# A change to a kernel

A Trainium2 kernel in Tile for eight cores. Each change is traced through the code before it is run; then its result is given, and at the end why.

## The inputs

From the reference program:

~~~python
kernel_name = 'mk_conv_preact_d2_conv_nhwc192_93ac73'
~~~

The reference program's inputs, by name, type and shape, before any split over the cores:

~~~text
x: bfloat16 [32, 56, 56, 192]
L0_conv_qkv_weight: bfloat16 [576, 192]
L0_conv_qkv_bias: bfloat16 [576]
L0_conv_proj_weight: bfloat16 [192, 192]
L0_conv_proj_bias: bfloat16 [192]
L0_conv_rel_bias_table: bfloat16 [169, 6]
L1_conv_Wv: bfloat16 [192, 192]
L1_conv_Wa: bfloat16 [192, 486]
L1_conv_ba: bfloat16 [486]
L1_conv_Wp: bfloat16 [192, 192]
L1_conv_bp: bfloat16 [192]
~~~

## The kernel

This version passes the check below. Parts that the changes do not touch are left out, as marked.

~~~python
from contextlib import nullcontext
import numpy as np
import ml_dtypes
import concourse.bass as bass
from concourse import mybir
from concourse.libnrt import PhysicalAddress
from concourse.replica_groups import get_dma_mask_from_physical
BF = mybir.dt.bfloat16
F32 = mybir.dt.float32
ALU = mybir.AluOpType
ACTF = mybir.ActivationFunctionType
AX = mybir.AxisListType
NIMG = 4
HW = 56
T = HW * HW
C = 192
SC = 32 ** -0.5
PIT = 60
PP = 58
def input_shard_spec():
    return {"x": (("core_a", "core_b", "hbm"), None, None, None)}
def _consts():
# ... lines 23 to 27 left out
    def g(a, b):
        same = (a[:, None] // 6 == b[None, :] // 6) & (a[:, None] >= 0) & (b[None, :] >= 0)
        return same.astype(np.float32) / 6.0
# ... lines 31 to 38 left out
    qq = (q >= 4).astype(int)
    def mask(row, col):
        reg = row * rr * 2 + col * qq
        return np.where(reg[:, None] != reg[None, :], -100.0, 0.0)
    def pair(a, b):
        out = np.zeros((128, 49), np.float32)
        out[0:49] = a
        out[64:113] = b
        return out
# ... lines 48 to 54 left out
    return c
def _ap(t, dims, off=0, p0=0):
    base = t.ap
    return bass.AP(t.tensor, t.offset + p0 * base[0][0] + off, dims)
def _compute(tc, ins, loc, nimg=NIMG, exchange=None):
    nc = tc.nc
    PE, DVE, ACT, POOL, SP = nc.tensor, nc.vector, nc.scalar, nc.gpsimd, nc.sync
    x = ins["x"].rearrange("b h w c -> b (h w) c")
    cs = {k: nc.inline_tensor(v, name="k_" + k) for k, v in _consts().items()}
    adram = nc.dram_tensor("adram", [nimg * 784, 1026], BF)
    with tc.sbuf_pool(name="res", bufs=1) as res, tc.sbuf_pool(name="w3", bufs=2) as w3:
        xT1 = res.tile([128, nimg, T], BF, name="xT1")
        xT2 = res.tile([128, nimg, T], BF, name="xT2")
        ident = res.tile([128, 128], BF, name="ident")
        gn = res.tile([128, 512], F32, name="gn")
        abd = [res.tile([128, 16, 756], BF, name=f"abd{i}") for i in range(2)]
        c0cm = tc.sbuf_pool(name="c0", bufs=1)
        c0 = c0cm.__enter__()
        wT1 = c0.tile([128, 576], BF, name="wT1")
        wT2 = c0.tile([128, 576], BF, name="wT2")
        pT1 = c0.tile([128, 192], BF, name="pT1")
        pT2 = c0.tile([128, 192], BF, name="pT2")
        pT1b = c0.tile([128, 128], BF, name="pT1b")
        pT2b = c0.tile([128, 128], BF, name="pT2b")
        sel = c0.tile([128, 98], BF, name="sel")
        msk = c0.tile([128, 245], BF, name="msk")
        tab1 = c0.tile([128, 6], BF, name="tab1")
        tab2 = c0.tile([128, 6], BF, name="tab2")
        bcol = c0.tile([128, 8], BF, name="bcol")
        wl = c0.tile([128, 486], BF, name="wl")
        wl2 = c0.tile([128, 486], BF, name="wl2")
        wa1 = res.tile([128, 486], BF, name="wa1")
        wa2 = res.tile([128, 486], BF, name="wa2")
        wv1 = res.tile([128, 192], BF, name="wv1")
        wv2 = res.tile([128, 192], BF, name="wv2")
        wp1 = res.tile([128, 192], BF, name="wp1")
        wp2 = res.tile([128, 192], BF, name="wp2")
        pbias = c0.tile([128, 2], F32, name="pbias")
        bias = res.tile([128, 6, 49], BF, name="bias")
        expB = res.tile([128, 6, 49], BF, name="expB")
        bqk = c0.tile([128, 4], F32, name="bqk")
# ... lines 96 to 98 left out
        def load_first():
# ... lines 100 to 116 left out
            ACT.dma_start(out=sel[:], in_=cs["sel"][:, :])
            def col(j, src, lo, n, p0=0):
                POOL.dma_start(out=bcol[p0:p0 + n, j:j + 1], in_=src[lo:lo + n].unsqueeze(1))
            for j in range(4):
                col(j, qb, 96 * j, 96)
# ... lines 122 to 142 left out
        def perms():
            def perm(dst, src, mul):
                DVE.tensor_scalar(out=dst.rearrange("p (q h) -> p q h", q=9),
                                  in0=src.rearrange("p (h q) -> p q h", q=9),
                                  scalar1=mul, scalar2=None, op0=ALU.mult)
            return [lambda: perm(wa1[:], wl[:], 0.25), lambda: perm(wa2[64:128], wl2[64:128], 0.25),
                    lambda: perm(wa2[0:1], wl2[0:1], 1.0)]
        pnames = {}
        def psp_name(psp):
            return pnames[id(psp)]
        def gn_pieces(stp, psp, src1, src2, res_, eps=1e-5, E=POOL):
            st = stp.tile([128, 2, 7, 6], F32, name="bnst")
            ag = stp.tile([128, 2, 2], F32, name="bnag")
            out, hold = [], []
            def s1(k):
                DVE.bn_stats(out=st[:, 0, k, :], in_=src1[:, 448 * k:448 * k + 448])
            def s2(k):
                DVE.bn_stats(out=st[64:128, 1, k, :], in_=src2[64:128, 448 * k:448 * k + 448])
            def both(k):
                s1(k)
                s2(k)
            if E is DVE:
                out += [lambda k=k, f=f: f(k) for f in (s1, s2) for k in range(7)]
            else:
                out += [lambda k=k: both(k) for k in range(7)]
            def final():
                DVE.memset(ag[0:64, 1, :], 0.0)
                DVE.bn_aggr(out=ag[:, 0, :], in_=st[:, 0])
                DVE.bn_aggr(out=ag[64:128, 1, :], in_=st[64:128, 1])
                m2 = stp.tile([128, 2, 1], F32, name="m2")
                DVE.tensor_tensor(out=m2[:], in0=ag[:, :, 0:1], in1=ag[:, :, 0:1], op=ALU.mult)
                DVE.tensor_tensor(out=ag[:, :, 1:2], in0=ag[:, :, 1:2], in1=m2[:], op=ALU.add)
                hold.append(m2)
            def final1():
                ps = psp.tile([128, 512], F32, name=psp_name(psp))
                PE.matmul(ps[:, 0:2], gn[:, 0:128], ag[:, 0, :], start=True, stop=False)
                PE.matmul(ps[:, 0:2], gn[:, 128:256], ag[:, 1, :], start=False, stop=True)
                PE.matmul(ps[:, 2:4], gn[:, 256:384], ag[:, 0, :], start=True, stop=False)
                PE.matmul(ps[:, 2:4], gn[:, 384:512], ag[:, 1, :], start=False, stop=True)
                hold.append(ps)
            def final2():
                m2, ps = hold
                mv = stp.tile([128, 2, 2], F32, name="mv")
                DVE.tensor_copy(mv[:].rearrange("p a b -> p (a b)"), ps[:, 0:4])
                sb = res_[0] if res_ else stp.tile([128, 2, 2], F32, name="sb")
                vr = stp.tile([128, 2, 1], F32, name="vr")
                mean, y = mv[:, :, 0:1], sb[:, :, 0:1]
                E.tensor_tensor(out=m2[:], in0=mean, in1=mean, op=ALU.mult)
                E.tensor_tensor(out=vr[:], in0=mv[:, :, 1:2], in1=m2[:], op=ALU.subtract)
                E.tensor_scalar(out=vr[:], in0=vr[:], scalar1=0.0, scalar2=eps, op0=ALU.max, op1=ALU.add)
                hold.extend([sb, vr, mean, y])
                if not res_:
                    res_.append(sb)
            def final3():
                m2, _, sb, vr, mean, y = hold
                I32 = mybir.dt.int32
                DVE.tensor_scalar(out=y.bitcast(I32), in0=vr[:].bitcast(I32), scalar1=1, scalar2=None,
                                  op0=ALU.logical_shift_right)
                DVE.tensor_scalar(out=y.bitcast(I32), in0=y.bitcast(I32), scalar1=-1, scalar2=0x5f3759df,
                                  op0=ALU.mult, op1=ALU.add)
                for _ in range(3):
                    E.tensor_tensor(out=m2[:], in0=y, in1=y, op=ALU.mult)
                    E.tensor_tensor(out=m2[:], in0=m2[:], in1=vr[:], op=ALU.mult)
                    E.tensor_scalar(out=m2[:], in0=m2[:], scalar1=-0.5, scalar2=1.5, op0=ALU.mult, op1=ALU.add)
                    E.tensor_tensor(out=y, in0=y, in1=m2[:], op=ALU.mult)
                E.tensor_tensor(out=m2[:], in0=mean, in1=y, op=ALU.mult)
                E.tensor_scalar(out=sb[:, :, 1:2], in0=m2[:], scalar1=-1.0, scalar2=None, op0=ALU.mult)
            out.append((final, final1, final2, final3))
            return out
        xp1s = [res.tile([128, 57, PP], BF, name=f"xp1_{i}") for i in range(2)]
        xp2s = [res.tile([128, 57, PP], BF, name=f"xp2_{i}") for i in range(2)]
        pl1s = [res.tile([128, 784], BF, name=f"pl1_{i}") for i in range(2)]
        pl2s = [res.tile([128, 784], BF, name=f"pl2_{i}") for i in range(2)]
        ptmp = res.tile([128, 14, 56], F32, name="ptmp")
        gn2 = {b: [res.tile([128, 2, 2], F32, name=f"gn2_{b}")] for b in range(nimg)}
        def prep_stats(b, psp):
            return gn_pieces(w3, psp, xT1[:, b, :], xT2[:, b, :], gn2[b])
        def prep_norm(b):
            xp1, xp2, pl1, pl2 = xp1s[b % 2], xp2s[b % 2], pl1s[b % 2], pl2s[b % 2]
            r = gn2[b]
            out = []
            def norm(j, h):
                sb, xp, xt = r[0], (xp1, xp2)[j], (xT1, xT2)[j]
                img = xt[:, b, :].rearrange("p (r c) -> p r c", r=56)[:, 28 * h:28 * h + 28]
                DVE.tensor_scalar(out=xp[:, 1 + 28 * h:29 + 28 * h, 2:58], in0=img, scalar1=sb[:, j, 0:1],
                                  scalar2=sb[:, j, 1:2], op0=ALU.mult, op1=ALU.add)
            def pool(j, h, step):
                xp, pl, sl = ((xp1, pl1, slice(0, 128)), (xp2, pl2, slice(64, 128)))[j]
                t = ptmp[sl]
                if step == 0:
                    POOL.tensor_tensor(out=t, in0=xp[sl, 1 + 28 * h:29 + 28 * h:2, 2:58],
                                       in1=xp[sl, 2 + 28 * h:29 + 28 * h:2, 2:58], op=ALU.add)
                    return
                POOL.tensor_tensor(out=pl[sl, 392 * h:392 * h + 392].rearrange("p (i j) -> p i j", i=14),
                                   in0=t[:, :, 0:56:2], in1=t[:, :, 1:56:2], op=ALU.add)
            for h in range(2):
                out += [[lambda j=j, h=h: norm(j, h)] + [lambda j=j, h=h, k=k: pool(j, h, k) for k in range(2)]
                        for j in range(2)]
            return out
        def weights(b, g, psp):
            pl1, pl2 = pl1s[b % 2], pl2s[b % 2]
            hold = []
            def first():
                L = psp.tile([128, 512], F32, name=psp_name(psp))
                hold.append(L)
                Lo = L[0:112, 0:486]
                PE.matmul(Lo, pl1[:, 112 * g:112 * g + 112], wa1[:], start=True, stop=False, skip_group_check=True)
                PE.matmul(Lo, pl2[:, 112 * g:112 * g + 112], wa2[:], start=False, stop=False, skip_group_check=True)
                nm = w3.tile([128, 54], BF, name="nm")
                hold.append(nm)
                DVE.tensor_reduce(out=nm[0:112], in_=Lo.rearrange("p (q h) -> p h q", q=9), axis=AX.X, op=ALU.max,
                                  negate=True)
            def second():
# ... lines 256 to 259 left out
                e = w3.tile([128, 486], BF, name="e")
                ACT.activation(e[0:112], Lo, ACTF.Exp, scale=SC)
                hold.append(e)
                s4 = w3.tile([128, 216], F32, name="s4")
                POOL.tensor_tensor(out=s4[0:112], in0=e[0:112, 0:216], in1=e[0:112, 216:432], op=ALU.add)
                POOL.tensor_tensor(out=s4[0:112, 0:108], in0=s4[0:112, 0:108], in1=s4[0:112, 108:216], op=ALU.add)
                rs = w3.tile([128, 54], F32, name="rs")
# ... lines 267 to 269 left out
            def third():
                e, rs = hold[2:]
                rb = w3.tile([128, 54], F32, name="rb")
                DVE.reciprocal(out=rb[0:112], in_=rs[0:112])
                an = w3.tile([128, 486], BF, name="an")
                DVE.tensor_tensor(out=an[0:112].rearrange("p (q h) -> p q h", q=9),
                                   in0=e[0:112].rearrange("p (q h) -> p q h", q=9),
                                   in1=_ap(rb[:], [[54, 112], [0, 9], [1, 54]]), op=ALU.mult)
                r0 = b * 784 + 112 * g
                SP.dma_start(out=bass.AP(adram[:, :].tensor, r0 * 1026, [[1026, 112], [108, 9], [1, 54]]),
                             in_=an[0:112].rearrange("p (q c) -> p q c", q=9))
            return first, second, third
        def weights_all(b, psp):
            return [weights(b, g, psp) for g in range(7)]
        def begin(f):
            if isinstance(f, tuple):
                f[0]()
                return list(f[1:])
            f()
            return []
        def run_all(fs):
            for f in fs:
                for g in begin(f):
                    g()
        As = {}
        def abd_load(b, g0, g1):
            k = 2 if g0 == 4 else (b + (g0 == 2)) % 2
            A = abd[k]
            nt = 8 * (g1 - g0)
            for n in range(0, 14, 2):
                off = (b * 784 + 112 * g0 + n) * 1026
                src = bass.AP(adram[:, :].tensor, off, [[108, 18], [14 * 1026, nt], [1, 108]])
                SP.dma_start(out=A[9 * n:9 * n + 18, 0:nt, 54 * n:54 * n + 108], in_=src)
            for g in range(g0, g1):
                As[(b, g)] = (A, 8 * (g - g0), (16, 16, 8)[k] * 756)
        NCH = nimg * 8
        zall = res.tile([128, NCH * 24], F32, name="zall")
        ENG = {mybir.EngineType.PE, mybir.EngineType.DVE, mybir.EngineType.Activation, mybir.EngineType.Pool}
        def layer0(safe):
# ... lines 309 to 315 left out
            ):
                NB = 2
                pnames[id(psO)] = "O"
                xns = [[a1.tile([128, T + 16], BF, name=f"xn{j}_{i}") for j in range(2)] for i in range(2)]
                qks = [a1.tile([96, 4, 408], BF, name=f"qk_{i}") for i in range(NB)]
                vts = [a1.tile([128, 4, 6, 33], BF, name=f"vt_{i}") for i in range(3)]
                Ps = [a1.tile([128, 1192], BF, name=f"P_{i}") for i in range(NB)]
                def gn_apply(b, E=POOL):
                    r = []
                    *stats, fin = gn_pieces(a2, psO, xT1[:, b, :], xT2[:, b, :], r, E=E)
                    xns_ = xns[b % 2]
                    ps_, is_ = T + 16, nimg * T
                    def norm(E, j, o, i):
                        sb = r[0]
                        if E is ACT:
                            ACT.activation(_ap(xns_[j][:], *o), _ap((xT1, xT2)[j][:, b, :], *i), ACTF.Identity,
                                           scale=sb[:, j, 0:1], bias=sb[:, j, 1:2])
                        else:
                            E.tensor_scalar(out=_ap(xns_[j][:], *o), in0=_ap((xT1, xT2)[j][:, b, :], *i),
                                            scalar1=sb[:, j, 0:1], scalar2=sb[:, j, 1:2], op0=ALU.mult, op1=ALU.add)
                    def wrap(Es):
                        for j in range(2):
                            norm(Es[j], j, ([[ps_, 128], [392, 7], [7, 7], [1, 4]], 343),
                                 ([[is_, 128], [392, 7], [56, 7], [1, 4]], 56 * 3 + 52))
                            norm(Es[j], j, ([[ps_, 128], [392, 7], [7, 7], [1, 3]], 343 + 4),
                                 ([[is_, 128], [392, 7], [56, 7], [1, 3]], 56 * 3))
                    def row(wi, Es):
                        for j in range(2):
                            for (ra, rb, u) in ([(0, 7, 7 * wi + 3)] if wi < 7 else [(0, 4, 52), (4, 7, 0)]):
                                n = rb - ra
                                norm(Es[j], j, ([[ps_, 128], [7, n], [49, 7], [1, 7]], 392 * wi + 7 * ra),
                                     ([[is_, 128], [56, n], [7, 7], [1, 7]], 56 * u + 3))
                                if wi == 7:
                                    norm(Es[j], j, ([[ps_, 128], [7, n], [1, 4]], 392 * wi + 343 + 7 * ra),
                                         ([[is_, 128], [56, n], [1, 4]], 56 * u + 52))
                                    norm(Es[j], j, ([[ps_, 128], [7, n], [1, 3]], 392 * wi + 343 + 7 * ra + 4),
                                         ([[is_, 128], [56, n], [1, 3]], 56 * u))
                    return stats, fin, wrap, [lambda Es=(ACT, POOL), wi=wi: row(wi, Es) for wi in range(8)]
# ... lines 354 to 362 left out
                if not safe:
# ... lines 364 to 375 left out
                    bps = psM.tile([128, 512], F32, name="mm")
# ... lines 377 to 379 left out
                    pps = psM.tile([128, 512], F32, name="mm")
# ... lines 381 to 383 left out
                    PE.matmul(pps[:, 1:2], pT2b[:], bcol[:, 5:6], start=False, stop=True)
                    def setup():
                        bview = bps[0:49, 0:294].rearrange("p (n a j) -> p j a n", a=2, j=3)
                        for p0 in (0, 64):
                            DVE.tensor_copy(bias[p0:p0 + 49].rearrange("p (j a) n -> p j a n", a=2), bview)
                        DVE.tensor_tensor(out=pbias[:], in0=pps[:, 0:2], in1=bcol[:, 6:8], op=ALU.add)
                        ACT.activation(expB[:], bias[:], ACTF.Exp)
                else:
                    for b in range(nimg):
                        for t in range(28):
                            xr = a2.tile([128, 192], BF, name="xr")
                            SP.dma_start(out=xr[0:112], in_=x[b, 112 * t:112 * t + 112, :])
                            for j, xt in enumerate((xT1, xT2)):
                                ps = psM.tile([128, 512], F32, name="mm")
                                PE.matmul(ps[:, 0:112], xr[0:112, 64 * j:64 * j + 128], ident[0:112, 0:112], start=True, stop=True)
                                DVE.tensor_copy(xt[:, b, 112 * t:112 * t + 112], ps[:, 0:112])
                    biasT = a1.tile([128, 6, 49], BF, name="biasT")
                    DVE.memset(biasT[:], 0.0)
                    ps = psM.tile([128, 512], F32, name="mm")
                    for p0 in (0, 64):
                        for h in range(6):
                            PE.matmul(ps[p0:p0 + 49, 49 * h:49 * h + 49], bias[p0:p0 + 49, h, :],
                                      ident[p0:p0 + 49, p0:p0 + 49], start=True, stop=True)
                        DVE.tensor_copy(biasT[p0:p0 + 49], ps[p0:p0 + 49, 0:294].rearrange("p (h n) -> p h n", h=6))
                    for f in gn0[0] + list(gn0[1]):
                        f()
                    def setup():
                        pass
                def front_qk(ch, js):
                    b, wi = divmod(ch, 8)
                    xn1, xn2 = xns[b % 2]
                    r1 = xn1[:, 392 * wi:392 * wi + 392]
                    r2 = xn2[:, 392 * wi:392 * wi + 392]
                    qk = qks[ch % NB]
                    for j in js:
                        ps = psM.tile([128, 512], F32, name="mm")
                        PE.matmul(ps[0:96, 0:392], wT1[:, 96 * j:96 * j + 96], r1, start=True, stop=False)
                        PE.matmul(ps[0:96, 0:392], wT2[:, 96 * j:96 * j + 96], r2, start=False, stop=True)
                        ACT.activation(qk[:, j, 0:392], ps[0:96, 0:392], ACTF.Identity, bias=bqk[0:96, j:j + 1],
                                       scale=SC if j < 2 else 1.0)
                def front(ch):
                    for hp in range(2):
                        front_qk(ch, (2 * hp, 2 * hp + 1))
                        front_v(ch, hp)
                def front_v(ch, hp):
                    b, wi = divmod(ch, 8)
                    xn1, xn2 = xns[b % 2]
                    vt = vts[ch % 3]
                    ps = psM.tile([128, 512], F32, name="mm")
                    for k in range(2):
                        for par in range(2):
                            o = ps[64 * par:64 * par + 64, 192 * k:192 * k + 192]
                            w0 = 392 * wi + 49 * (4 * hp + 2 * k + par)
                            PE.matmul(o, xn1[:, w0:w0 + 64], wT1[:, 384:576], start=True, stop=False, skip_group_check=True)
                            PE.matmul(o, xn2[:, w0:w0 + 64], wT2[:, 384:576], start=False, stop=True, skip_group_check=True)
                    DVE.tensor_copy(vt[:, 2 * hp:2 * hp + 2, :, 0:32],
                                    ps[:, 0:384].rearrange("p (k h e) -> p k h e", k=2, h=6))
                def qk_mms(S, ch, a, c, bia, extra=None):
                    wi = ch % 8
                    qk = qks[ch % NB]
                    first = True
                    for j in range(3):
                        st = True
                        if bia is not None:
                            PE.matmul(S[:, j, 0:392], ident[:], _ap(bia[:], [[294, 128], [49, 2], [0, 4], [1, 49]], 98 * j),
                                      start=True, stop=False, skip_group_check=True)
                            st = False
                        if wi == 7:
                            PE.matmul(S[:, j, 0:392], ident[:], _ap(msk[:], [[245, 128], [0, 2], [1, 196]]),
                                      start=st, stop=False, skip_group_check=True)
                        else:
                            o = S[:, j, 0:392].rearrange("p (a e) -> p a e", a=2)[:, :, 147:196]
                            PE.matmul(o, ident[:], _ap(msk[:], [[245, 128], [0, 2], [1, 49]], 196),
                                      start=st, stop=False, skip_group_check=True)
                    for pr in range(4):
                        for hh in range(2):
# ... lines 460 to 476 left out
                def scores(ch):
                    P = Ps[ch % NB]
                    mx = None
                    if safe:
                        S = psA.tile([128, 3, 512], F32, name="S")
                        qk_mms(S, ch, 0, 2, biasT)
                        mx = a2.tile([128, 24], BF, name="mx")
                        DVE.tensor_reduce(out=mx[:].rearrange("p (j e) -> p j e", j=3),
                                          in_=S[:, :, 0:392].rearrange("p j (e n) -> p j e n", n=49),
                                          axis=AX.X, op=ALU.max, negate=True)
                    S = psA.tile([128, 3, 512], F32, name="S")
                    qk_mms(S, ch, 2, 0, bias if safe else None, mx)
                    ACT.activation(P[:, 0:1176].rearrange("p (j e) -> p j e", j=3), S[:, :, 0:392], ACTF.Exp)
                    if not safe:
                        pv = P[:, 0:1176].rearrange("p (h k n) -> p h k n", h=6, k=4)
                        POOL.tensor_tensor(out=pv, in0=pv, in1=_ap(expB[:], [[294, 128], [49, 6], [0, 4], [1, 49]]), op=ALU.mult)
                ons, ots = {}, {}
                def av(ch):
                    P, vt = Ps[ch % NB], vts[ch % 3]
                    on = a2.tile([128, 4, 192], BF, name="on")
                    for hc in range(2):
                        O = psO.tile([128, 512], F32, name="O")
                        for k in range(2):
                            pr = 2 * hc + k
                            for h in range(6):
                                hh, r = divmod(h, 3)
                                for par in range(2):
                                    sl = slice(64 * par, 64 * par + 49)
                                    p0 = (r * 2 + hh) * 196 + pr * 49
                                    PE.matmul(O[64 * par:64 * par + 64, 198 * k + 33 * h:198 * k + 33 * h + 33],
                                              P[sl, p0:p0 + 64], vt[sl, pr, h, :], start=True, stop=True, skip_group_check=True)
                        Ov = O[:, 0:396].rearrange("p (e c) -> p e c", c=33)
                        z0 = 24 * ch + 12 * hc
                        DVE.reciprocal(out=zall[:, z0:z0 + 12], in_=Ov[:, :, 32])
                        DVE.tensor_tensor(out=on[:, 2 * hc:2 * hc + 2, :].rearrange("p k (h e) -> p (k h) e", h=6),
                                          in0=Ov[:, :, 0:32], in1=_ap(zall[:], [[NCH * 24, 128], [1, 12], [0, 32]], z0), op=ALU.mult)
                    ons[ch] = on
                def transp(ch):
                    on = ons.pop(ch)
                    ot = []
                    for j in range(2):
                        ps = psM.tile([128, 512], F32, name="mm")
                        for pr in range(4):
                            PE.matmul(ps[:, 98 * pr:98 * pr + 98], on[:, pr, 64 * j:64 * j + 128], sel[:], start=True, stop=True)
                        o = a2.tile([128, 392], BF, name=f"o{j}")
                        ACT.activation(o[:], ps[:, 0:392], ACTF.Copy)
                        ot.append(o)
                    ots[ch] = ot
                def proj(ch):
                    b, wi = divmod(ch, 8)
                    ot = ots.pop(ch)
                    v1, v2 = (o[:].rearrange("p (w r c) -> p r w c", w=8, r=7) for o in ot)
                    for (l1, l2, dst, sl, j) in ((pT1[:, 0:128], pT2[:, 0:128], xT1, slice(0, 128), 0),
                                                 (pT1b[:], pT2b[:], xT2, slice(64, 128), 1)):
                        ps = psM.tile([128, 512], F32, name="mm")
                        po = ps[:, 0:392]
                        PE.matmul(po, l1, v1, start=True, stop=False)
                        PE.matmul(po, l2, v2, start=False, stop=True)
                        pv = po.rearrange("p (r c) -> p r c", r=7)
                        img = dst[sl, b, :].rearrange("p (r c) -> p r c", r=56)
                        rows = [(0, 7, 7 * wi + 3)] if wi < 7 else [(0, 4, 52), (4, 7, 0)]
                        for (ra, rb, u) in rows:
                            for (ca, cb, uc) in ((0, 53, 3), (53, 56, 0)):
                                d = img[:, u:u + rb - ra, uc:uc + cb - ca]
                                DVE.scalar_tensor_tensor(out=d, in0=pv[sl, ra:rb, ca:cb], scalar=pbias[sl, j:j + 1],
                                                         in1=d, op0=ALU.add, op1=ALU.add)
                plan, after = {}, {}
                def put(ch, f, *later):
                    plan.setdefault(ch, []).append(f)
                    for d, g in later:
                        after.setdefault(ch + d, []).append(g)
                def put_stats(chs, stats, fin):
                    for ch, f in zip(chs, stats):
                        put(ch, f)
                    put(chs[-1], fin[0], (1, fin[1]), (1, fin[2]), (2, fin[3]))
                for wi in range(3, 8):
                    put(wi - 3, gn0[3][wi])
                for b, chs in zip(range(1, nimg), ((0, 0, 1, 1, 2, 2, 3), (4, 5, 6, 7, 8, 9, 10), (12, 13, 14, 15, 16, 17, 18))):
                    stats, fin, wrap, rows_ = gn_apply(b)
                    put_stats(chs, stats, fin)
                    put(8 * b - 3, lambda wrap=wrap: wrap((ACT, POOL)))
                    for wi in range(8):
                        put(8 * b - 3 + wi, rows_[wi])
                last = []
                if not safe:
                    clear = clears()
                    for k in range(len(clear)):
                        put(k, clear[k])
                    for k, f in enumerate(perms()):
                        put((11, 12, 15)[k], f)
                    put(17, prefill)
                    if nimg == NIMG:
                        *stats, fin = prep_stats(0, psO)
                        put_stats((9, 10, 11, 12, 13, 14, 15), stats, fin)
                        pools = []
                        for ch, (f, p0, p1) in zip((17, 18, 18, 19), prep_norm(0)):
                            put(ch, f)
                            pools += [p0, p1]
                        for k, f in enumerate(pools):
                            put(18 + k - (k > 6), f)
                        *stats, fin = prep_stats(1, psO)
                        put_stats((19, 20, 20, 21, 22, 24, 26), stats, fin)
                        for ch, (f, g, h) in zip((22, 23, 24, 25, 26, 27, 28), weights_all(0, psO)):
                            put(ch, f, (1, g), (2, h))
                        put(28, lambda: abd_load(0, 0, 2))
                        put(30, lambda: abd_load(0, 2, 4))
                if safe or nimg != NIMG:
                    last = prep_stats(0, psO) + [tuple(t) for t in prep_norm(0)] + prep_stats(1 % nimg, psO) + weights_all(0, psO)
                    last += [lambda: abd_load(0, 0, 2), lambda: abd_load(0, 2, 4)]
                gn0[3][0]()
                gn0[2]((DVE, DVE))
                gn0[3][1]()
                front(0)
                gn0[3][2]()
                setup()
                for ch in range(NCH + 1):
                    for f in after.get(ch, []):
                        f()
                    if ch < NCH:
                        scores(ch)
                    if ch > 0:
                        av(ch - 1)
                    if ch == NCH - 1 and not safe:
                        ranges(0, 24 * ch - 24)
                    if ch == NCH and not safe:
                        ranges(1, 24 * ch)
                        flags(psO)
                    if ch + 1 < NCH:
                        front(ch + 1)
                    if ch > 0:
                        transp(ch - 1)
                    work = plan.get(ch, [])
                    for f in work[:1]:
                        f()
                    if ch > 0:
                        proj(ch - 1)
                    for f in work[1:]:
                        f()
                run_all(last)
        def clears():
            def pads():
                for t in xp1s + xp2s:
                    POOL.memset(t[:, 0, :], 0.0)
                    POOL.memset(t[:, :, 0:2], 0.0)
            out = [pads]
            for t in pl2s:
                def f(t=t):
                    POOL.memset(t[0:64, :], 0.0)
                    POOL.memset(t[0:1, :], 1.0)
                out.append(f)
            az = [a[:].rearrange("p a b -> p (a b)").bitcast(F32) for a in abd[:2]]
            return out + [lambda a=a, k=k: POOL.memset(a[:, 864 * k:864 * k + 864], 0.0) for a in az for k in range(7)]
        def prefill():
            for b in range(nimg):
                for k in range(2):
                    SP.dma_start(out=adram[784 * b + 392 * k:784 * b + 392 * k + 392, :].flatten().rearrange("(p f) -> p f", p=112),
                                 in_=abd[k][0:112].rearrange("p a b -> p (a b)")[:, 0:3591])
        fr = res.tile([128, 6], F32, name="fr")
        fk = res.tile([128, 6], F32, name="fk")
        flag = res.tile([1, 1], mybir.dt.int32, name="flag")
        fone = res.tile([128, 1], F32, name="fone")
        fsum = res.tile([128, 1], F32, name="fsum")
        def ranges(k, hi, lo=[0]):
            z = zall[:, lo[0] if k else 0:hi]
            lo[0] = hi
            DVE.tensor_reduce(out=fr[:, 2 * k:2 * k + 1], in_=z, axis=AX.X, op=ALU.max)
            DVE.tensor_reduce(out=fr[:, 2 * k + 1:2 * k + 2], in_=z, axis=AX.X, op=ALU.min)
            if k == 0:
                DVE.memset(fone[:], 1.0)
                DVE.tensor_reduce(out=fr[:, 4:5], in_=bias[:], axis=AX.XY, op=ALU.max)
                DVE.tensor_reduce(out=fr[:, 5:6], in_=bias[:], axis=AX.XY, op=ALU.min)
        def flags(psp):
            for j, (lim, op) in enumerate(((1e30, ALU.is_le), (1e-30, ALU.is_ge)) * 2 + ((40.0, ALU.is_le), (-40.0, ALU.is_ge))):
                DVE.tensor_scalar(out=fk[:, j:j + 1], in0=fr[:, j:j + 1], scalar1=lim, scalar2=None, op0=op)
            DVE.tensor_reduce(out=fsum[:], in_=fk[:], axis=AX.X, op=ALU.add)
            fp = psp.tile([128, 512], F32, name="O")
            PE.matmul(fp[0:1, 0:1], fsum[:], fone[:], start=True, stop=True)
            DVE.tensor_scalar(out=flag[:], in0=fp[0:1, 0:1], scalar1=767.5, scalar2=None, op0=ALU.is_lt)
# ... lines 655 to 668 left out
        ):
            pnames[id(psN)] = "mm"
            abd.append(b1.tile([128, 8, 756], BF, name="abd2"))
            for k in range(4):
                POOL.memset(abd[2][:].rearrange("p a b -> p (a b)").bitcast(F32)[:, 756 * k:756 * k + 756], 0.0)
            ys2s = [b1.tile([128, 448], BF, name=f"ys2_{i}") for i in range(2)]
# ... lines 675 to 678 left out
            land = [b1.tile([128, 7, 768], BF, name=f"land{i}") for i in range(3)]
            sends = []
            def deliver(b, g, ob):
                if exchange is None:
                    SP.dma_start(out=loc[b][448 * g:448 * g + 448, :].rearrange("(p a) c -> p (a c)", a=4), in_=ob)
                else:
                    sends.append((b, g, ob))
            def im2col(b, i):
                xp1, xp2 = xp1s[b % 2], xp2s[b % 2]
                xc = b3.tile([128, 2, 252], BF, name="xc")
                d = [[57 * PP, 128], [2, 28], [PP, 3], [1, 3]]
                DVE.tensor_copy(_ap(xc[:], [[504, 128], [9, 28], [3, 3], [1, 3]]), _ap(xp1[:], d, 2 * i * PP + 1))
                DVE.tensor_copy(_ap(xc[:], [[504, 128], [9, 28], [3, 3], [1, 3]], 252), _ap(xp2[:], d, 2 * i * PP + 1))
                xcs[(b, i)] = xc
            def values(b, i):
                xc = xcs.pop((b, i))
                vp = psN.tile([128, 512], F32, name="mm")
                for half in range(2):
                    o = vp[0:126, 192 * half:192 * half + 192]
                    PE.matmul(o, xc[:, 0, 126 * half:126 * half + 126], wv1[:], start=True, stop=False)
                    PE.matmul(o, xc[:, 1, 126 * half:126 * half + 126], wv2[:], start=False, stop=True)
                vs = b3.tile([128, 2, 192], BF, name="vs")
                ACT.activation(vs[0:126].rearrange("p a c -> p (a c)"), vp[0:126, 0:384], ACTF.Copy)
                vss[(b, i)] = vs
            def aggregate(b, i):
# ... lines 704 to 706 left out
                if ii == 0:
                    Y[(b, g)] = (psY.tile([128, 512], F32, name="Y0"), psY.tile([128, 512], F32, name="Y1"), set())
# ... lines 709 to 731 left out
            def fold_out(b, g):
                Y0, Y1, _ = Y.pop((b, g))
                ys1 = b2.tile([128, 448], BF, name="ys1")
                ys2 = ys2s[g % 2]
                ACT.activation(ys1[:], Y0[:, 0:448], ACTF.Copy)
                ACT.activation(ys2[64:128], Y1[64:128, 0:448], ACTF.Copy)
                ob = b4.tile([128, 4, 192], BF, name="ob")
                yss[(b, g)] = (ys1, ys2, ob)
            def project(b, g, k):
                ys1, ys2, ob = yss[(b, g)]
                ps = psN.tile([128, 512], F32, name="mm")
                for u in range(2):
                    a = 2 * k + u
                    p0, p1 = 448 * g + a, 448 * g + 448
                    o = ps[0:112, 192 * u:192 * u + 192]
                    PE.matmul(ps[0:112, 192 * u:192 * u + 128], xT1[:, b, p0:p1:4], ident[:], start=u == 0,
                              stop=False, skip_group_check=True)
                    PE.matmul(ps[0:112, 192 * u + 128:192 * u + 192], xT2[:, b, p0:p1:4],
                              ident[:, 64:128], start=False, stop=False, skip_group_check=True)
                    PE.matmul(o, ys1[:, a::4], wp1[:], start=False, stop=False, skip_group_check=True)
                    PE.matmul(o, ys2[:, a::4], wp2[:], start=False, stop=True, skip_group_check=True)
                ACT.activation(ob[0:112, 2 * k:2 * k + 2].rearrange("p a c -> p (a c)"), ps[0:112, 0:384], ACTF.Copy)
                if k == 1:
                    yss.pop((b, g))
                    deliver(b, g, ob[0:112].rearrange("p a c -> p (a c)"))
            opened = []
            def open_exchange():
                if exchange is not None:
                    e = len(opened)
                    opened.append(exchange(e // 7, e % 7, land[e % 3][0:112]))
            def send_exchange():
                if sends and exchange is not None:
                    b, g, ob = sends.pop(0)
                    opened[7 * b + g](ob)
            rows = [(b, i) for b in range(nimg) for i in range(28)]
            with tc.manual_schedule(engines=ENG | {mybir.EngineType.SP}):
                im2col(*rows[0])
                im2col(*rows[1])
                values(*rows[0])
                tail, late = [], {}
                for t, (b, i) in enumerate(rows):
                    g, ii = divmod(i, 4)
                    if i == 0:
                        todo = {}
                        if b + 1 < nimg:
                            for k, (f, p0, p1) in enumerate(prep_norm(b + 1)):
                                todo[k] = (f, ((2 + k, p0), (3 + k, p1)))
                            for k, (f, h, l) in enumerate(weights_all(b + 1, psN)):
                                todo[11 + 2 * k - k // 6] = (f, ((1, h), (4, l)))
                        if b + 2 < nimg:
                            *st, fin = prep_stats(b + 2, psN)
                            for k, f in enumerate(st):
                                todo[(4, 5, 6, 7, 8, 9, 10)[k]] = (f, ())
                            todo[12] = (fin[0], tuple((1 + j, f) for j, f in enumerate(fin[1:])))
                    if i == 0 and b:
                        abd_load(b, 2, 4)
                    if i == 2:
                        abd_load(b, 4, 5)
                    if i == 9:
                        abd_load(b, 5, 7)
                    if i == 24 and b + 1 < nimg:
                        abd_load(b + 1, 0, 2)
                    if ii == 0:
                        send_exchange()
                    if t >= 6 and ii == 2:
                        open_exchange()
                    if t + 2 < len(rows):
                        im2col(*rows[t + 2])
                    if t + 1 < len(rows):
                        values(*rows[t + 1])
                    if tail and ii >= 2:
                        tail.pop(0)()
                    for f in late.pop(t, []):
                        f()
                    if i in todo:
                        f, later = todo[i]
                        f()
                        for d, h in later:
                            late.setdefault(t + d, []).append(h)
                    aggregate(b, i)
                    if ii == 0 and t > 0:
                        bp, ip = rows[t - 1]
                        fold_out(bp, ip // 4)
                        tail = [lambda k=k, bp=bp, ip=ip: project(bp, ip // 4, k) for k in range(2)]
                for k in sorted(late):
                    for f in late[k]:
                        f()
                fold_out(nimg - 1, 6)
                project(nimg - 1, 6, 0)
                send_exchange()
                open_exchange()
                project(nimg - 1, 6, 1)
                send_exchange()
def kernel(tc, ins, outs):
    nc = tc.nc
    out = outs[0].rearrange("b h w c -> b (h w) c")
    def route(phys, node_id, logical):
        home = logical - logical % 8
        chip = [PhysicalAddress.from_phys(phys // 8 * 8 + p, node_id=node_id) for p in range(8)]
        (pa,) = [c for c in chip if c.to_logical() == home]
        return {"pid": pa.pnc, "routing_id": pa.rid, "dma_engine_mask": get_dma_mask_from_physical(phys, pa.phys)}
    def arrivals(arm):
        chip = [PhysicalAddress.from_phys(arm.pa.phys // 8 * 8 + p, node_id=arm.pa.node_id) for p in range(8)]
        return sum(bin(route(c.phys, c.node_id, c.to_logical())["dma_engine_mask"]).count("1")
                   for c in chip if c.to_logical() != arm.logical)
    def exchange(b, g, land):
        p0, n = 448 * g * C, 768
        block = tc.collective(replica_groups=[list(range(8))], shared_outs=[land], sems=1, alternate_barrier_sems=True)
        cc = block.__enter__()
# ... lines 841 to 856 left out
~~~

## The check

Each version is built for the chip and then run in the instruction-level simulator with its race detector on. The run must end, and the outputs must be finite and agree with the reference within bounds. A version can fail by a data race, a semaphore race, a deadlock, NaN or inf, wrong values, a read of memory that it has not written, or a refusal by the build. The simulator fills memory that was never written with NaN and refuses most reads of bytes that still belong to an earlier tile. Tile gives a tile its slot at its first write; tiles of one tag take their slots in the order in which the code first writes them, while other ready work may be reordered; a deadlock over slots is found when the kernel is built.

## Change 1, to the kernel above

~~~diff
--- before.py
+++ after.py
@@ -150,7 +150,7 @@
         pnames = {}
         def psp_name(psp):
             return pnames[id(psp)]
-        def gn_pieces(stp, psp, src1, src2, res_, eps=1e-5, E=POOL):
+        def gn_pieces(stp, psp, src1, src2, res_, eps=1e-5, E=POOL, halves=True):
             st = stp.tile([128, 2, 7, 6], F32, name="bnst")
             ag = stp.tile([128, 2, 2], F32, name="bnag")
             out, hold = [], []
@@ -163,6 +163,8 @@
                 s2(k)
             if E is DVE:
                 out += [lambda k=k, f=f: f(k) for f in (s1, s2) for k in range(7)]
+            elif halves:
+                out += [lambda k=k, f=f: f(k) for k in range(7) for f in (s1, s2)]
             else:
                 out += [lambda k=k: both(k) for k in range(7)]
             def final():
@@ -215,8 +217,8 @@
         pl2s = [res.tile([128, 784], BF, name=f"pl2_{i}") for i in range(2)]
         ptmp = res.tile([128, 14, 56], F32, name="ptmp")
         gn2 = {b: [res.tile([128, 2, 2], F32, name=f"gn2_{b}")] for b in range(nimg)}
-        def prep_stats(b, psp):
-            return gn_pieces(w3, psp, xT1[:, b, :], xT2[:, b, :], gn2[b])
+        def prep_stats(b, psp, halves=False):
+            return gn_pieces(w3, psp, xT1[:, b, :], xT2[:, b, :], gn2[b], halves=halves)
         def prep_norm(b):
             xp1, xp2, pl1, pl2 = xp1s[b % 2], xp2s[b % 2], pl1s[b % 2], pl2s[b % 2]
             r = gn2[b]
@@ -421,10 +423,6 @@
                         PE.matmul(ps[0:96, 0:392], wT2[:, 96 * j:96 * j + 96], r2, start=False, stop=True)
                         ACT.activation(qk[:, j, 0:392], ps[0:96, 0:392], ACTF.Identity, bias=bqk[0:96, j:j + 1],
                                        scale=SC if j < 2 else 1.0)
-                def front(ch):
-                    for hp in range(2):
-                        front_qk(ch, (2 * hp, 2 * hp + 1))
-                        front_v(ch, hp)
                 def front_v(ch, hp):
                     b, wi = divmod(ch, 8)
                     xn1, xn2 = xns[b % 2]
@@ -540,58 +538,70 @@
                                 d = img[:, u:u + rb - ra, uc:uc + cb - ca]
                                 DVE.scalar_tensor_tensor(out=d, in0=pv[sl, ra:rb, ca:cb], scalar=pbias[sl, j:j + 1],
                                                          in1=d, op0=ALU.add, op1=ALU.add)
-                plan, after = {}, {}
-                def put(ch, f, *later):
-                    plan.setdefault(ch, []).append(f)
-                    for d, g in later:
-                        after.setdefault(ch + d, []).append(g)
-                def put_stats(chs, stats, fin):
-                    for ch, f in zip(chs, stats):
-                        put(ch, f)
-                    put(chs[-1], fin[0], (1, fin[1]), (1, fin[2]), (2, fin[3]))
+                plan = {}
+                def put(ch, slot, f):
+                    plan.setdefault((ch, slot), []).append(f)
+                def work(ch, slot):
+                    for f in plan.pop((ch, slot), []):
+                        f()
+                def put_stats(slots, stats, fin):
+                    for (ch, slot), f in zip(slots, stats):
+                        put(ch, slot, f)
+                    ch = slots[-1][0] + (slots[-1][1] == "B")
+                    put(ch, "A", fin[0])
+                    put(ch + 1, "M", fin[1])
+                    put(ch + 1, "A", fin[2])
+                    put(ch + 2, "S", fin[3])
+                AAB = lambda *chs: [(ch, k) for ch in chs for k in "AAB"]
                 for wi in range(3, 8):
-                    put(wi - 3, gn0[3][wi])
-                for b, chs in zip(range(1, nimg), ((0, 0, 1, 1, 2, 2, 3), (4, 5, 6, 7, 8, 9, 10), (12, 13, 14, 15, 16, 17, 18))):
+                    put(wi - 3, "B", gn0[3][wi])
+                where = {1: [(-1, "B")] * 6 + AAB(0, 1) + [(2, "A")] * 2, 2: AAB(3, 4, 5, 6) + [(7, "A")] * 2,
+                         3: AAB(8, 14) + [(15, "B"), (16, "B")] + AAB(17) + [(18, "A")] * 3}
+                for b in range(1, nimg):
                     stats, fin, wrap, rows_ = gn_apply(b)
-                    put_stats(chs, stats, fin)
-                    put(8 * b - 3, lambda wrap=wrap: wrap((ACT, POOL)))
-                    for wi in range(8):
-                        put(8 * b - 3 + wi, rows_[wi])
+                    put_stats(where[b], stats, fin)
+                    put(8 * b - 4, "B", rows_[0])
+                    put(8 * b - 3, "B", lambda wrap=wrap: wrap((ACT, POOL)))
+                    for wi in range(1, 8):
+                        put(8 * b - 4 + wi, "B", rows_[wi])
                 last = []
-                if not safe:
-                    clear = clears()
-                    for k in range(len(clear)):
-                        put(k, clear[k])
+                if safe:
+                    last = prep_stats(0, psO) + [tuple(t) for t in prep_norm(0)] + weights_all(0, psO)
+                    last += [lambda: abd_load(0, 0, 2), lambda: abd_load(0, 2, 4)]
+                else:
+                    for k, f in enumerate(clears()):
+                        put((0, 0, 1, 1, 2, 2, 3, 3, 6, 6, 7, 7, 8, 8, 9, 9, 10)[k], "B", f)
                     for k, f in enumerate(perms()):
-                        put((11, 12, 15)[k], f)
-                    put(17, prefill)
-                    if nimg == NIMG:
-                        *stats, fin = prep_stats(0, psO)
-                        put_stats((9, 10, 11, 12, 13, 14, 15), stats, fin)
-                        pools = []
-                        for ch, (f, p0, p1) in zip((17, 18, 18, 19), prep_norm(0)):
-                            put(ch, f)
-                            pools += [p0, p1]
-                        for k, f in enumerate(pools):
-                            put(18 + k - (k > 6), f)
-                        *stats, fin = prep_stats(1, psO)
-                        put_stats((19, 20, 20, 21, 22, 24, 26), stats, fin)
-                        for ch, (f, g, h) in zip((22, 23, 24, 25, 26, 27, 28), weights_all(0, psO)):
-                            put(ch, f, (1, g), (2, h))
-                        put(28, lambda: abd_load(0, 0, 2))
-                        put(30, lambda: abd_load(0, 2, 4))
-                if safe or nimg != NIMG:
-                    last = prep_stats(0, psO) + [tuple(t) for t in prep_norm(0)] + prep_stats(1 % nimg, psO) + weights_all(0, psO)
-                    last += [lambda: abd_load(0, 0, 2), lambda: abd_load(0, 2, 4)]
+                        put(19 + k, "A", f)
+                    put(12, "B", prefill)
+                    *stats, fin = prep_stats(0, psO, True)
+                    put_stats(AAB(9, 10, 11, 12) + [(13, "A")] * 2, stats, fin)
+                    pools = []
+                    for ch, (f, p0, p1) in zip((15, 15, 16, 16), prep_norm(0)):
+                        put(ch, "A", f)
+                        pools += [p0, p1]
+                    for ch, f in zip((15, 16, 17, 18, 19, 20, 22, 23), pools):
+                        put(ch, "B", f)
+                    for ch, fs in zip((22, 23, 24, 25, 26, 27, 28), weights_all(0, psO)):
+                        for c, k, f in zip((ch, ch, ch + 1), "MNA", fs):
+                            put(c, k, f)
+                    put(26, "B", lambda: abd_load(0, 0, 2))
+                    put(28, "B", lambda: abd_load(0, 2, 4))
+                def qkv(ch, js, hp):
+                    if ch < NCH:
+                        front_qk(ch, js)
+                        if hp is not None:
+                            front_v(ch, hp)
                 gn0[3][0]()
                 gn0[2]((DVE, DVE))
                 gn0[3][1]()
-                front(0)
+                qkv(0, (0, 1), 0)
+                qkv(0, (2, 3), 1)
+                setup()
                 gn0[3][2]()
-                setup()
+                work(-1, "B")
                 for ch in range(NCH + 1):
-                    for f in after.get(ch, []):
-                        f()
+                    work(ch, "S")
                     if ch < NCH:
                         scores(ch)
                     if ch > 0:
@@ -601,17 +611,19 @@
                     if ch == NCH and not safe:
                         ranges(1, 24 * ch)
                         flags(psO)
-                    if ch + 1 < NCH:
-                        front(ch + 1)
+                    qkv(ch + 1, (0, 1), 0)
+                    work(ch, "M")
+                    qkv(ch + 1, (2, 3), None)
+                    work(ch, "N")
                     if ch > 0:
                         transp(ch - 1)
-                    work = plan.get(ch, [])
-                    for f in work[:1]:
-                        f()
+                    work(ch, "A")
+                    if ch + 1 < NCH:
+                        front_v(ch + 1, 1)
                     if ch > 0:
                         proj(ch - 1)
-                    for f in work[1:]:
-                        f()
+                    work(ch, "B")
+                assert not plan
                 run_all(last)
         def clears():
             def pads():
@@ -773,16 +785,25 @@
                     g, ii = divmod(i, 4)
                     if i == 0:
                         todo = {}
+                        def at(row, f, *later):
+                            todo.setdefault(row, []).append((f, later))
+                        def at_stats(rows_, n):
+                            *st, fin = prep_stats(n, psN)
+                            for k, f in zip(rows_, st):
+                                at(k, f)
+                            at(rows_[-1] + 1, fin[0], *((1 + j, f) for j, f in enumerate(fin[1:])))
                         if b + 1 < nimg:
+                            r0 = 8 if b == 0 else 0
                             for k, (f, p0, p1) in enumerate(prep_norm(b + 1)):
-                                todo[k] = (f, ((2 + k, p0), (3 + k, p1)))
+                                at(r0 + k, f, (2 + k, p0), (3 + k, p1))
+                            r0 = 15 if b == 0 else 11
                             for k, (f, h, l) in enumerate(weights_all(b + 1, psN)):
-                                todo[11 + 2 * k - k // 6] = (f, ((1, h), (4, l)))
-                        if b + 2 < nimg:
-                            *st, fin = prep_stats(b + 2, psN)
-                            for k, f in enumerate(st):
-                                todo[(4, 5, 6, 7, 8, 9, 10)[k]] = (f, ())
-                            todo[12] = (fin[0], tuple((1 + j, f) for j, f in enumerate(fin[1:])))
+                                at(r0 + 2 * k - k // 6, f, (1, h), (4, l))
+                        if b == 0:
+                            at_stats((0, 0, 1, 1, 2, 2, 3), 1)
+                            at_stats((5, 6, 7, 12, 13, 14, 16), 2)
+                        elif b + 2 < nimg:
+                            at_stats((4, 5, 6, 7, 8, 9, 10), b + 2)
                     if i == 0 and b:
                         abd_load(b, 2, 4)
                     if i == 2:
@@ -803,8 +824,7 @@
                         tail.pop(0)()
                     for f in late.pop(t, []):
                         f()
-                    if i in todo:
-                        f, later = todo[i]
+                    for f, later in todo.get(i, []):
                         f()
                         for d, h in later:
                             late.setdefault(t + d, []).append(h)
~~~

### Trace

1. Hunks in order.
 - `gn_pieces` gains `halves`. When true and `E` is not DVE, it returns 14 pieces, `s1`/`s2` alternating, instead of 7. Touches tag `bnst`.
 - `prep_stats` gets `halves=False` as its default.
 - `front` is removed.
 - Layer 0's planner now has keys (ch, slot) with slots S, M, N, A, B, and drops `after`. Stats, rows, clears, perms, prefill, norms, pools, weights and `abd_load` of image 0 all move. Image 1's statistics leave layer 0. Touches `xns`, `xp1s`, `pl1s`, `adram`, `abd`, and PSUM tags "O" and "mm".
 - The chunk loop splits the front: `front_v(ch + 1, 1)` comes after `transp` and slot A; `setup()` comes before `gn0[3][2]`.
 - The second part: `todo` holds lists; image 1's statistics run in image 0's rows; image 1's norms and weights start later there.

2. Do the piece counts match the slot lists? `zip` would drop pieces silently.
 - `where[1]`: 6 + 6 + 2 = 14.
 - `where[2]`: 12 + 2 = 14.
 - `where[3]`: `AAB(8, 14)` 6, two B slots 8, `AAB(17)` 11, three A slots 14.
 - `prep_stats(0, psO, True)`: `AAB(9, 10, 11, 12)` 12 plus 2 = 14.
 - In the second part `halves` is False: 7 pieces, with 7 rows in each of the three tuples.
 - `clears()` returns 1 + 2 + 14 = 17, and its tuple has 17 entries.
 No `st` column stays unwritten, so `bn_aggr` reads only written bytes.

3. Does each statistic finish before its consumer? By `put_stats`:
 - Image 1: `fin[0]` 2A, `fin[1]` 3M, `fin[2]` 3A, `fin[3]` 4S; `rows_[0]` at 4B.
 - Image 2: 7A, 8M, 8A, 9S; `rows_[0]` at 12B.
 - Image 3: 18A, 19M, 19A, 20S; `rows_[0]` at 20B.
 - `prep_stats(0)`: 13A, 14M, 14A, 15S; the norms at 15A and 16A.
 Each `final3` is written ahead of its reader. In `gn_apply`, `r[0]` exists because `final2` appended it.

4. Are raw images read before `proj` adds to them? `proj(8b)` runs in trip 8b+1. Image 3's statistics end at 18A and its `proj` starts in trip 25. Rows wi run at trip 8b-4+wi and `proj` of the same rows at 8b+wi+1. Row 7 runs at 8b+3, when `proj` of wi 0 and 1 has touched rows 3 to 16; row 7 reads rows 52 to 55 and 0 to 2. Wrap at 8b-3 precedes any `proj`. In the other direction, `prep_stats(0)` starts at 9A while `proj(7)` is in trip 8, so it sees the finished image.

5. Does `front_v` read unwritten columns of `xns`? It reads `xn1[:, w0:w0 + 64]`; with the last w0 = 392wi+343 it runs 15 columns into the next window. Row wi+1 therefore has to precede it. Chunk 0: rows 0 and 1 were issued first. Chunk 1 in trip 0: row 2 is issued after `setup()` and before the loop. Chunk 2 in trip 1: row 3 at 0B. Chunk 8 in trip 7: rows 4B and 5B, wrap 5B. Chunk 24 in trip 23: 20B and 21B. Row 0 now precedes wrap, but row 0 writes columns 0 to 342 and wrap writes 343 to 391. The 16 tail columns are filled, if anywhere, in left-out lines that the diff does not touch.

6. Buffer reuse. `xns[0]` is rewritten from 12B; image 0's last front is in trip 6. `xns[1]` is rewritten from 20B; image 1's last front is in trip 14. `front_v(ch + 1, 1)` writes `vts[(ch+1)%3]`, whose previous reader `av(ch-2)` was in trip ch-1; `av(ch)` reads it in trip ch+1. No live data is hit.

7. Does the "O" tag now block? A statistics tile lives from M to A of one trip. Between them come `front_qk`, slot N and `transp`, which use "mm"; trips 3, 8, 14 and 19 have no N work. Weights: `first` at M and `second` at N of the same trip, with only `front_qk` between. `av` takes its "O" tiles before M. Even one slot could serve this order, so the unprinted `bufs` does not decide it.

8. Slots of `sb` in pool a2. Image 0's is last read at 4B (row 7), image 1's is written from 4S and read to 11B, image 2's from 9S to 19B, image 3's from 20S. At most two are live. Before the change, image 1's was read in trip 12's plan while image 2's `fin[3]` stood at the head of trip 12, so two were live in code order there too. The a2 `bufs` is left out, but the need does not rise. The `bnst` tiles of images 1, 2 and 3 do not overlap: `fin[0]` at 2A precedes the first write at 3A, and 7A precedes 8A.

9. Slots of w3, `bufs=2`. `second` of g+1 at (ch+1, N) writes a new `e` and `rs` while `third` of g at (ch+1, A) still has to read the old pair: two live. `second` of g+2 comes one trip later, after that `third`. Two slots suffice. `ag`, `m2` and `mv` of image 0 have w3 to themselves in layer 0.

10. Inputs of `weights(0, g)`. Perms at 19A, 20A, 21A; first use 22M. Pools at 15B to 18B finish half 0 (columns 0 to 391); 19B, 20B, 22B, 23B finish half 1. g = 0 at 22M reads columns 0 to 111; g = 3 at 25M reads 336 to 447, after 23B. `ptmp` sees each step 0 followed by its own step 1. Pads and `pl2` memsets come at 0B and 1B, before.

11. DRAM. Clears end at 10B, prefill is at 12B, and the first `third` at 23A. Thirds for g 0 and 1 fall at 23A and 24A, `abd_load(0, 0, 2)` at 26B; g 2 and 3 at 25A and 26A, load at 28B; g 6 at 29A. Writers precede readers in code. One SP queue is not completion order: the Trainium skill says that a DMA reading what an earlier one wrote needs the earlier completion semaphore. The same pairs of transfers remain in the same relative order, and Tile generates the waits.

12. `assert not plan`. Keys span (-1, B), run before the loop, to 29A; the loop covers 0 to 32 in all five slots. For `safe`, the same keys except the else branch. `where` covers images 1 to 3, which fits `nimg=NIMG`; the calls in `kernel` are left out. `setup()` still follows all six "mm" tiles of chunk 0, so the order against `bps` and `pps` is unchanged.

13. Is image 1 loaded at (-1, B)? No load is printed from `gn0[3][0]()` onward, and `setup` is printed whole; in the previous version image 1's first statistics stood at trip 0 with no load between. The `safe` branch fills `xT1` for every image beforehand.

14. Second part, b = 0. Image 1's pieces in rows 0 to 3, `fin` at 4, 5, 6, 7; norms at 8 to 11; pools at 10 to 17 in order; weights first at 15, 17, 19, 21, 23, 25, 26. g 0 needs pools up to 13, g 3 at 21 those up to 17. Thirds at 19, 21, 23, 25, 27, 29, 30. Loads: (1,0,2) at t = 24, (1,2,4) at 28, (1,4,5) at 30, (1,5,7) at 37; each follows its thirds. At t = 27 `late` holds third g 4 before second g 6, so `e` needs two slots. `im2col` of image 1 starts at t = 26, after the norms.

15. "mm" there: `fin[1]` of image 2 at t = 18 comes after `second` of g 1 frees L; `fin[2]` at 19 precedes g 2's `first`. For b = 1, `fin[0]` at row 11 leads to 12 and 13 in the same way. Before, statistics tile and L were both live from 13 to 14, so the need shrinks. In the `safe` path image 1's statistics also come here, so `gn2[1]` is filled once either way.

16. Weighing: no fault was found. The riskiest new access is `front_v` of chunk 1 reading into window 2, closed by `gn0[3][2]()` before the loop; next is `abd_load(1, 5, 7)`, closed by the last third at t = 30. What remains uncertain lies in left-out pool sizes, whose demand does not grow. The forecast is that the version will pass.

Verdict before the run: it passes the check (chance of passing: 88 in 100).

### Result

The version passed the check.

## Why change 1 passed

A near version read memory that it had not written, or went out of bounds:

~~~text
concourse.bass_interp.WorkerFailure: Worker process crashed during simulation: 1 (exit code 1), 2 (exit code 1), 3 (exit code 1), 4 (exit code 1), 5 (exit code 1), 6 (exit code 1), 7 (exit code 1), 8 (exit code 1)
Worker 1 raised RuntimeError: Attempt to read data for sbuf tensor gn2_1_142 (id: 45) accessed memory that's uninitialized
(The other workers' errors are in this exception's `raised`, and on stderr.)
~~~

From that version to this one:

~~~diff
--- before.py
+++ after.py
@@ -794,13 +794,13 @@
                             at(rows_[-1] + 1, fin[0], *((1 + j, f) for j, f in enumerate(fin[1:])))
                         if b + 1 < nimg:
-                            r0 = 6 if b == 0 else 0
+                            r0 = 8 if b == 0 else 0
                             for k, (f, p0, p1) in enumerate(prep_norm(b + 1)):
                                 at(r0 + k, f, (2 + k, p0), (3 + k, p1))
-                            r0 = 14 if b == 0 else 11
+                            r0 = 15 if b == 0 else 11
                             for k, (f, h, l) in enumerate(weights_all(b + 1, psN)):
                                 at(r0 + 2 * k - k // 6, f, (1, h), (4, l))
                         if b == 0:
                             at_stats((0, 0, 1, 1, 2, 2, 3), 1)
-                            at_stats((9, 10, 11, 13, 15, 17, 19), 2)
+                            at_stats((5, 6, 7, 12, 13, 14, 16), 2)
                         elif b + 2 < nimg:
                             at_stats((4, 5, 6, 7, 8, 9, 10), b + 2)
~~~

The narrow place is image 1's normalization in the second part. The old plan issued `prep_stats(1, psO)` in layer 0; now `at_stats((0, 0, 1, 1, 2, 2, 3), 1)` does it in image 0's rows, just ahead of the reader.

Seven pieces end at row 3, so `fin[0]` falls at row 4 and the others at `t` = 5, 6 and 7. The tile `gn2[1]` gets its values only in `final3`, at 7: `y` is `sb[:, :, 0:1]`, and the last line writes `sb[:, :, 1:2]`. `final2` only makes views and writes `m2`, `mv` and `vr`. `r0 = 8 if b == 0 else 0` puts the four norms at rows 8 to 11, one row later.

The near version had `r0 = 6`. At `t` = 6 `late` ran `final2`, then `todo` ran the first norm, which reads `sb[:, 0, 0:1]` and `sb[:, 0, 1:2]`. That matches the refused read of `gn2_1_142`. At row 7 `late` runs before `todo`, so the first norm alone came too early. The message names the tile but not the reading instruction; in the printed code the first norm is the only reader of `gn2[1]` issued ahead of `final3`.

The rule, from Tile's dependency tracking and the message: a read issued before the write gets no edge from it. What a chip would do with the near version was not run.

The trace in hindsight. The forecast was right. Step 14 decided it: "`fin` at 4, 5, 6, 7; norms at 8 to 11". It did not spell out that `final3` alone fills `gn2[1]`, and step 16 ranked other accesses as riskier.

Step 4 is false in "when `proj` of wi 0 and 1 has touched rows 3 to 16". Slot B follows `proj(ch - 1)`, so in trip 8b+3 wi 0, 1 and 2 are done, rows 3 to 23. Row 7 reads rows 52 to 55 and 0 to 2, so the conclusion stands. Its trip numbers hold for images 1 to 3; image 0's rows 3 to 7 run at trip wi-3, row 7 at 4B after `proj` of wi 0 to 3 (rows 3 to 30), with the same conclusion.

Step 6 is false in "`av(ch)` reads it in trip ch+1": `vts[(ch+1)%3]` is read by `av(ch+1)`, in trip ch+2, while `av(ch)` reads `vts[ch%3]`. The write in trip ch still precedes that read, so the conclusion stands.

Steps 5, 8, 12 and 13 left the tail columns, a2's `bufs`, the calls in `kernel` and image 1's load to unprinted lines. The pass shows that none of these fails the check.

To carry over. When a producer chain with delayed stages moves into the same loop as its reader, find the stage that last writes what the reader takes from the shared tile. Compare its trip, and the order of the lists inside that trip, with the reader's first trip.
